# Rescheduling the last fed shared-expert tile at the end of the attention pipeline: slot tables, PSUM banks for its up projection, and early weight-split slots

A Trainium2 kernel in raw Bass, reviewed for correctness before it was run.

## The reference

~~~python
import numpy as np
import jax
import jax.numpy as jnp
def _softmax(x, axis=-1):
    return jax.nn.softmax(x, axis=axis)
def _gelu(x):
    return jax.nn.gelu(x, approximate=True)
def _silu(x):
    return jax.nn.silu(x)
def _sigmoid(x):
    return jax.nn.sigmoid(x)
def _layernorm(x, axis=-1, eps=1e-05):
    m = jnp.mean(x, axis=axis, keepdims=True)
    v = jnp.var(x, axis=axis, keepdims=True)
    return (x - m) / jnp.sqrt(v + eps)
def _scatter_add(tgt, idx, src, axis=0):
    return tgt.at[idx].add(src)
def _segment_sum(src, seg, n):
    return jax.ops.segment_sum(src, seg, n)
kernel_name = 'mk_seq_preln_d1_jaxref_r4_7b0c52'
def setup_inputs(seed: int=0):
    np.random.seed(seed)
    _w = jnp.asarray
    def _L0_attn_setup():
        import jax, jax.numpy as jnp
        import numpy as np
        HID = 256
        NH = 4
        HD = HID // NH
        KS = 4
        C = 64
        EPS = 1e-05
        B = 4
        L = 1024
        def _causal_dwconv(x, w):
            xc = jnp.moveaxis(x, 1, 2)
            y = jax.lax.conv_general_dilated(xc, w, window_strides=(1,), padding=[(w.shape[-1] - 1, 0)], dimension_numbers=('NCH', 'OIH', 'NCH'), feature_group_count=w.shape[0])
            return jnp.moveaxis(jax.nn.silu(y), 1, 2)
        def _forward(x, Wq, Wk, Wv, Wb, conv_q, conv_k, conv_v, g, Wo):
            Bx, Lx, _ = x.shape
            N = Lx // C
            q = _causal_dwconv(x @ Wq, conv_q).reshape(Bx, Lx, NH, HD)
            k = _causal_dwconv(x @ Wk, conv_k).reshape(Bx, Lx, NH, HD)
            v = _causal_dwconv(x @ Wv, conv_v).reshape(Bx, Lx, NH, HD)
            q = q / jnp.linalg.norm(q, axis=-1, keepdims=True)
            k = k / jnp.linalg.norm(k, axis=-1, keepdims=True)
            beta = jax.nn.sigmoid(x @ Wb)
            Q = q.reshape(Bx, N, C, NH, HD)
            K = k.reshape(Bx, N, C, NH, HD)
            V = v.reshape(Bx, N, C, NH, HD)
            bta = beta.reshape(Bx, N, C, NH, 1)
            Kb = K * bta
            Vb = V * bta
            A = jnp.einsum('bnihd,bnjhd->bnij', Kb, K)
            T0 = jnp.eye(C, dtype=x.dtype) - jnp.tril(A, -1)
            col = jnp.arange(C)
            def body(i, T):
                row = jax.lax.dynamic_slice_in_dim(T, i, 1, axis=2)[:, :, 0]
                acc = jnp.einsum('bnj,bnjc->bnc', row, T)
                new_row = jnp.where(col < i, row + acc, row)
                return jax.lax.dynamic_update_slice_in_dim(T, new_row[:, :, None, :], i, axis=2)
            T = jax.lax.fori_loop(1, C, body, T0)
            W = jnp.einsum('bnij,bnjhd->bnihd', T, Kb)
            U = jnp.einsum('bnij,bnjhd->bnihd', T, Vb)
            def chunk_step(S, inp):
                q_i, k_i, w_i, u0 = inp
                Sd = jnp.diagonal(S, axis1=-2, axis2=-1)
                u_i = u0 - w_i * Sd[:, None]
                o_inter = q_i * Sd[:, None]
                A_i = jnp.tril(jnp.einsum('bchd,bchd->bc', q_i, k_i))
                o_intra = A_i[:, :, None, None] * u_i
                S = S + jnp.einsum('bchd,bche->bhde', k_i, u_i)
                return (S, o_inter + o_intra)
            xs = tuple((jnp.moveaxis(a, 1, 0) for a in (Q, K, W, U)))
            S0 = jnp.zeros((Bx, NH, HD, HD), x.dtype)
            S, O = jax.lax.scan(chunk_step, S0, xs)
            o = jnp.moveaxis(O, 0, 1).reshape(Bx, Lx, NH, HD)
            o = o * jax.lax.rsqrt(jnp.mean(o * o, axis=-1, keepdims=True) + EPS) * g
            out = o.reshape(Bx, Lx, NH * HD) @ Wo
            return (out, S)
        def _reference_tuple_inner(x, Wq, Wk, Wv, Wb, conv_q, conv_k, conv_v, g, Wo):
            return _forward(x, Wq, Wk, Wv, Wb, conv_q, conv_k, conv_v, g, Wo)
        key = jax.random.key(seed)
        ks = jax.random.split(key, 9)
        return {'x': jax.random.normal(ks[0], (B, L, HID), jnp.float32), 'Wq': jax.random.normal(ks[1], (HID, HID), jnp.float32) * 0.02, 'Wk': jax.random.normal(ks[2], (HID, HID), jnp.float32) * 0.02, 'Wv': jax.random.normal(ks[3], (HID, HID), jnp.float32) * 0.02, 'Wb': jax.random.normal(ks[4], (HID, NH), jnp.float32) * 0.02, 'conv_q': jax.random.normal(ks[5], (HID, 1, KS), jnp.float32) * 0.5, 'conv_k': jax.random.normal(ks[6], (HID, 1, KS), jnp.float32) * 0.5, 'conv_v': jax.random.normal(ks[7], (HID, 1, KS), jnp.float32) * 0.5, 'g': jnp.ones((HD,), jnp.float32), 'Wo': jax.random.normal(ks[8], (HID, HID), jnp.float32) * 0.02}
    _L0_attn_in = _L0_attn_setup()
    def _L0_ffn_setup():
        import jax, jax.numpy as jnp
        import numpy as np
        D = 256
        F = 4 * D
        E = 8
        NS = 2
        TOP_K = 2
        B, S = (2, 256)
        key = jax.random.key(seed)
        ks = jax.random.split(key, 7)
        w = 1.0 / np.sqrt(D)
        wf = 1.0 / np.sqrt(F)
        return {'x': jax.random.normal(ks[0], (B, S, D), jnp.float32), 'centroids': jax.random.normal(ks[1], (E, D), jnp.float32) * w, 'routing_bias': jnp.zeros((E,), jnp.float32), 'Wfc_r': jax.random.normal(ks[2], (E, F, D), jnp.float32) * w, 'Wproj_r': jax.random.normal(ks[3], (E, D, F), jnp.float32) * wf, 'Wfc_sh': jax.random.normal(ks[4], (NS, F, D), jnp.float32) * w, 'Wproj_sh': jax.random.normal(ks[5], (NS, D, F), jnp.float32) * wf}
    _L0_ffn_in = _L0_ffn_setup()
    _d = {'L0_attn_x': _L0_attn_in['x'], 'L0_attn_Wq': _L0_attn_in['Wq'], 'L0_attn_Wk': _L0_attn_in['Wk'], 'L0_attn_Wv': _L0_attn_in['Wv'], 'L0_attn_Wb': _L0_attn_in['Wb'], 'L0_attn_conv_q': _L0_attn_in['conv_q'], 'L0_attn_conv_k': _L0_attn_in['conv_k'], 'L0_attn_conv_v': _L0_attn_in['conv_v'], 'L0_attn_g': _L0_attn_in['g'], 'L0_attn_Wo': _L0_attn_in['Wo'], 'L0_ffn_centroids': _L0_ffn_in['centroids'], 'L0_ffn_routing_bias': _L0_ffn_in['routing_bias'], 'L0_ffn_Wfc_r': _L0_ffn_in['Wfc_r'], 'L0_ffn_Wproj_r': _L0_ffn_in['Wproj_r'], 'L0_ffn_Wfc_sh': _L0_ffn_in['Wfc_sh'], 'L0_ffn_Wproj_sh': _L0_ffn_in['Wproj_sh']}
    _x0 = _d['L0_attn_x']
    _d['L0_attn_x'] = jax.random.normal(jax.random.fold_in(jax.random.key(seed), 1), (2, 2048, 256), dtype=_x0.dtype)
    del _x0
    return _d
def reference(L0_attn_x, L0_attn_Wq, L0_attn_Wk, L0_attn_Wv, L0_attn_Wb, L0_attn_conv_q, L0_attn_conv_k, L0_attn_conv_v, L0_attn_g, L0_attn_Wo, L0_ffn_centroids, L0_ffn_routing_bias, L0_ffn_Wfc_r, L0_ffn_Wproj_r, L0_ffn_Wfc_sh, L0_ffn_Wproj_sh):
    def _L0_attn_ref(x, Wq, Wk, Wv, Wb, conv_q, conv_k, conv_v, g, Wo):
        import jax, jax.numpy as jnp
        import numpy as np
        HID = 256
        NH = 4
        HD = HID // NH
        KS = 4
        C = 64
        EPS = 1e-05
        B = 4
        L = 1024
        def _causal_dwconv(x, w):
            xc = jnp.moveaxis(x, 1, 2)
            y = jax.lax.conv_general_dilated(xc, w, window_strides=(1,), padding=[(w.shape[-1] - 1, 0)], dimension_numbers=('NCH', 'OIH', 'NCH'), feature_group_count=w.shape[0])
            return jnp.moveaxis(jax.nn.silu(y), 1, 2)
        def _forward(x, Wq, Wk, Wv, Wb, conv_q, conv_k, conv_v, g, Wo):
            Bx, Lx, _ = x.shape
            N = Lx // C
            q = _causal_dwconv(x @ Wq, conv_q).reshape(Bx, Lx, NH, HD)
            k = _causal_dwconv(x @ Wk, conv_k).reshape(Bx, Lx, NH, HD)
            v = _causal_dwconv(x @ Wv, conv_v).reshape(Bx, Lx, NH, HD)
            q = q / jnp.linalg.norm(q, axis=-1, keepdims=True)
            k = k / jnp.linalg.norm(k, axis=-1, keepdims=True)
            beta = jax.nn.sigmoid(x @ Wb)
            Q = q.reshape(Bx, N, C, NH, HD)
            K = k.reshape(Bx, N, C, NH, HD)
            V = v.reshape(Bx, N, C, NH, HD)
            bta = beta.reshape(Bx, N, C, NH, 1)
            Kb = K * bta
            Vb = V * bta
            A = jnp.einsum('bnihd,bnjhd->bnij', Kb, K)
            T0 = jnp.eye(C, dtype=x.dtype) - jnp.tril(A, -1)
            col = jnp.arange(C)
            def body(i, T):
                row = jax.lax.dynamic_slice_in_dim(T, i, 1, axis=2)[:, :, 0]
                acc = jnp.einsum('bnj,bnjc->bnc', row, T)
                new_row = jnp.where(col < i, row + acc, row)
                return jax.lax.dynamic_update_slice_in_dim(T, new_row[:, :, None, :], i, axis=2)
            T = jax.lax.fori_loop(1, C, body, T0)
            W = jnp.einsum('bnij,bnjhd->bnihd', T, Kb)
            U = jnp.einsum('bnij,bnjhd->bnihd', T, Vb)
            def chunk_step(S, inp):
                q_i, k_i, w_i, u0 = inp
                Sd = jnp.diagonal(S, axis1=-2, axis2=-1)
                u_i = u0 - w_i * Sd[:, None]
                o_inter = q_i * Sd[:, None]
                A_i = jnp.tril(jnp.einsum('bchd,bchd->bc', q_i, k_i))
                o_intra = A_i[:, :, None, None] * u_i
                S = S + jnp.einsum('bchd,bche->bhde', k_i, u_i)
                return (S, o_inter + o_intra)
            xs = tuple((jnp.moveaxis(a, 1, 0) for a in (Q, K, W, U)))
            S0 = jnp.zeros((Bx, NH, HD, HD), x.dtype)
            S, O = jax.lax.scan(chunk_step, S0, xs)
            o = jnp.moveaxis(O, 0, 1).reshape(Bx, Lx, NH, HD)
            o = o * jax.lax.rsqrt(jnp.mean(o * o, axis=-1, keepdims=True) + EPS) * g
            out = o.reshape(Bx, Lx, NH * HD) @ Wo
            return (out, S)
        def _reference_tuple_inner(x, Wq, Wk, Wv, Wb, conv_q, conv_k, conv_v, g, Wo):
            return _forward(x, Wq, Wk, Wv, Wb, conv_q, conv_k, conv_v, g, Wo)
        return _reference_tuple_inner(x, Wq, Wk, Wv, Wb, conv_q, conv_k, conv_v, g, Wo)[0]
    def _L0_ffn_ref(x, centroids, routing_bias, Wfc_r, Wproj_r, Wfc_sh, Wproj_sh):
        import jax, jax.numpy as jnp
        import numpy as np
        D = 256
        F = 4 * D
        E = 8
        NS = 2
        TOP_K = 2
        B, S = (2, 256)
        raw = jnp.einsum('bsd,ed->bse', x, centroids)
        routing_scores = jax.nn.sigmoid(raw)
        balanced = jax.nn.sigmoid(raw + routing_bias)
        _, top_idx = jax.lax.top_k(balanced, TOP_K)
        gathered = jnp.take_along_axis(routing_scores, top_idx, axis=-1)
        top_w = jax.nn.softmax(gathered, axis=-1)
        combine = jnp.sum(jax.nn.one_hot(top_idx, E, dtype=x.dtype) * top_w[..., None], axis=-2)
        h_sh = jax.nn.gelu(jnp.einsum('bsd,nfd->bsnf', x, Wfc_sh), approximate=False)
        shared_out = jnp.einsum('bsnf,ndf->bsd', h_sh, Wproj_sh)
        h_r = jax.nn.gelu(jnp.einsum('bsd,efd->bsef', x, Wfc_r), approximate=False)
        expert_out = jnp.einsum('bsef,edf->bsed', h_r, Wproj_r)
        routed_out = jnp.einsum('bsed,bse->bsd', expert_out, combine)
        return x + shared_out + routed_out
    x = L0_attn_x
    x = x + _L0_attn_ref(_layernorm(x, axis=-1), L0_attn_Wq, L0_attn_Wk, L0_attn_Wv, L0_attn_Wb, L0_attn_conv_q, L0_attn_conv_k, L0_attn_conv_v, L0_attn_g, L0_attn_Wo)
    x = x + _L0_ffn_ref(_layernorm(x, axis=-1), L0_ffn_centroids, L0_ffn_routing_bias, L0_ffn_Wfc_r, L0_ffn_Wproj_r, L0_ffn_Wfc_sh, L0_ffn_Wproj_sh)
    return x
_drawn_inputs = setup_inputs
def setup_inputs(seed=0):
    import zlib
    import numpy as np
    out = dict(_drawn_inputs(seed))
    spreads = {'L0_attn_g': (1.0, 0.2), 'L0_ffn_routing_bias': (0.0, 0.1)}
    factors = {}
    for name, (base, spread) in spreads.items():
        noise = np.random.default_rng([zlib.crc32(name.encode()), seed]).standard_normal(out[name].shape)
        drawn = base * np.exp(spread * noise) if base else spread * noise
        out[name] = jnp.asarray(drawn.astype(out[name].dtype))
    for name, factor in factors.items():
        out[name] = (out[name] * factor).astype(out[name].dtype)
    return out
~~~

## The kernel before

This version passed the check below.

Parts that the change does not touch are left out, as marked.

~~~python
from contextlib import ExitStack
import numpy as np
import concourse.bass as bass
from concourse import mybir
ALU = mybir.AluOpType
ACT = mybir.ActivationFunctionType
F32 = mybir.dt.float32
F16 = mybir.dt.float16
I32 = mybir.dt.int32
AX_X = mybir.AxisListType.X
P = 128
BATCH, SEQ, D = 2, 2048, 256
TOK = BATCH * SEQ
NH, HD = 4, 64
CH = 64
TAPS = 4
EPS = 1e-5
DB = D // P
GRP = 512
GT = GRP // P
GROUPS = TOK // GRP
ROUNDS = GROUPS // BATCH
GCH = GRP // CH
LEVELS = 6
FF = 1024
FB = FF // P
N_SH, N_RT, TOPK = 2, 8, 2
SLOTS = N_SH + N_RT
PIECE = 1024
PIECES = 2 * DB * FF // PIECE
SH_PIECES = N_SH * PIECES
RT_PIECES = N_RT * PIECES
CONSTS_MADE = 2 + 2 * BATCH
CONSTS_IN = 16 * 10
ROUTE_IN = 9
PROJ = 4 * DB
PROJ_ORDER = (2, 3, 6, 7, 4, 5, 0, 1)
CONV_ORDER = (2, 3, 4, 5, 0, 1)
XT = 256
SLOTS_A = 16
XB = XT // P
X_TILES = TOK // XT
TTOK = TOK // P
FULL_TILES = TOK * TOPK // XT
PAIR_TILES = N_RT * P // XT
R_TILES = FULL_TILES + PAIR_TILES
IDX_COLS = R_TILES * XB
X_SCALE = 256.0
W_SCALE = 256.0
H_SCALE = 64.0
def row_tile(n, h):
    return (SEQ // XT) * (n % BATCH) + (GRP // XT) * (n // BATCH) + h
FED = 7
FED_ROWS = [row_tile(n, 0) for n in range(FED)]
REST_ROWS = [row_tile(n, 1) for n in range(FED)] + [row_tile(n, h) for n in range(FED, GROUPS) for h in range(GRP // XT)]
EARLY = 5
FINAL = len(REST_ROWS) - EARLY
G_EARLY, G_ROUTED = FED, FED + EARLY
G_FINAL = G_ROUTED + R_TILES
U_EARLY, U_ROUTED = N_SH * FED, N_SH * (FED + EARLY)
U_FINAL = U_ROUTED + R_TILES
PEELED = 8
L_TILES = R_TILES + N_SH * FINAL
TABLE_STEPS = (2, 4)
LANE_TILES = 8
LANES_HOT = TTOK // LANE_TILES
EP = 16
ROUTER_AT = (0, GROUPS + 3)
ROUTER_STEPS = {0: (2,), 1: (3,), 2: (5,), 3: (4,), 4: (6,)}
CONST_ROOM = RT_PIECES * PIECE - 2 * GRP
EARLY_AT = {(slot, t): (SLOTS_A // 2) * (t - GROUPS - 1) + slot // 2
            for t in (GROUPS + 1, GROUPS + 2) for slot in range(1, SLOTS_A, 2)}
LOADS = [1, 1, 1, 2, 1, 2, 2, 2, 2, 2]
TABLE_PIECE = RT_PIECES - 8
TABLE_ROOM = TABLE_PIECE * PIECE
assert EP + sum(LOADS) == RT_PIECES and len(LOADS) == N_SH * EARLY
def pieces_of(k):
    return range(EP + sum(LOADS[:k]), EP + sum(LOADS[:k + 1]))
class Ring:
    def __init__(self, banks, fills, sem_full, sem_empty):
        self.banks, self.fills = banks, fills
        self.at = {name: i for i, (name, _) in enumerate(fills)}
        self.sem_full, self.sem_empty = sem_full, sem_empty
        self.count = {e: sum(o == e for _, o in fills) for e in sem_empty}
        self.rank = [sum(o == e for _, o in fills[:i]) for i, (_, e) in enumerate(fills)]
    def bank(self, name):
        return self.banks[self.at[name] % len(self.banks)]
    def full(self, n, name):
        return self.sem_full, n * len(self.fills) + self.at[name] + 1
    def empty(self, n, name):
        i = self.at[name]
        e = self.fills[i][1]
        return self.sem_empty[e], n * self.count[e] + self.rank[i] + 1
# ... lines 94 to 100 left out
FRONT_FILLS = (
    [(f"proj{m}", "act") for m in PROJ_ORDER[:6]]
    + [("ssq", "act"), (f"proj{PROJ_ORDER[6]}", "act")]
    + [(f"tokK{h}", "dve") for h in range(2)]
    + [(f"proj{PROJ_ORDER[7]}", "act")]
    + [(f"KT{d}", "act") for d in range(DB)]
    + [("AT", "dve"), ("edges", "act"), ("X", "act")]
)
BACK_FILLS = (
    [("Y1", "act"), ("Z1", "dve")]
    + [(f"{w}{s - (w == 'XT')}", "dve" if w == "Z" else "act") for s in range(2, LEVELS) for w in ("Y", "XT", "Z")]
)
TAIL_FILLS = (
    [(f"ZK{d}", "dve") for d in range(DB)]
    + [("corr", "dve"), ("oss", "dve")]
    + [(f"rms{d}", "dve") for d in range(DB)]
    + [(f"attn{h}", "dve") for h in range(2)]
    + [(f"x2nT{d}", "act") for d in range(DB)]
    + [("logits", "dve")]
)
AHEAD_FILLS = [(f"xnT{d}", "dve") for d in range(DB)]
DOWN_SLOTS = {1: (0, 0), 3: (0, 1), 5: (1, 0), 6: (1, 1)}
UP_SLOT = SLOTS_A - 4 * N_SH
class Tile:
    def __init__(self, g, rows=None, k=None, half=None):
        self.g, self.rows, self.k, self.half = g, rows, k, half
    @property
    def routed(self):
        return self.rows is None
    @property
    def i(self):
        return self.g - G_ROUTED
    @property
    def par(self):
        return self.k if self.half is not None else self.g % 2
    @property
    def turn(self):
        return self.g - G_EARLY
    @property
    def stores(self):
        return self.g // 2 if self.g < G_ROUTED else (G_ROUTED + self.g - G_FINAL) // 2
    @property
    def scatters(self):
        return self.half - G_ROUTED // 2 if self.half is not None else self.i // 2
# ... lines 145 to 155 left out
    def loaded(self):
        return self.shared() - sum(g % 2 == self.par for g in range(FED))
def fed_tile(n):
    return Tile(n, FED_ROWS[n])
def early_tile(v):
# ... lines 161 to 168 left out
def late_units(eng, turn, up, down, between=None, spare=None, looped=L_TILES):
# ... lines 170 to 172 left out
    def step(k):
        if k + 1 < len(units):
            up(*units[k + 1])
        if k + 2 < len(units) and units[k + 2][1] == 0:
            turn(units[k + 2][0])
        down(*units[k])
        if spare and k + 1 < len(LOADS):
            spare(k + 1)
        if between:
# ... lines 182 to 196 left out
ACC_ROWS = FED_ROWS + REST_ROWS[:EARLY]
assert G_ROUTED % 2 == 0 and R_TILES % 2 == 0
SUM_UNITS = range(2, N_SH * FINAL + 1)
PER_SUM = G_ROUTED // (len(SUM_UNITS) - 1)
assert PER_SUM * (len(SUM_UNITS) - 1) == G_ROUTED
def sums_at(u):
    own = [("final", u // N_SH - 1)] if u % N_SH == 0 else []
    kept = range(PER_SUM * (u - 2), min(PER_SUM * (u - 1), G_ROUTED))
    return own + [("acc", q) for q in kept]
SUMS = [s for u in SUM_UNITS for s in sums_at(u)]
# ... lines 207 to 209 left out
SCATTER_LAG = 4
def run_attention(front, back, tail, ahead, down=None, up=None, extra=None, lead=False):
    for t in range(GROUPS + 4):
        for slot in range(SLOTS_A):
            own = ((back, t - 2, GROUPS), (tail, t - 3, GROUPS), (front, t - 1, GROUPS), (ahead, t, GROUPS))
            fed = ((down, t - 5, FED), (up, t - 4, FED))
            for stage, n, last in (fed + own if lead else own + fed):
                if stage and 0 <= n < last:
                    stage(slot, n, n % BATCH)
            if extra:
                extra(slot, t)
SPLIT_AT = [(8, 1), (9, 1), (13, 1), (14, 1), (8, 2), (9, 2), (13, 2), (14, 2)]
def build(nc, x, w_proj, conv_w, g_col, w_o, cent, bias, w_ffn,
          ident, lvl_masks, eye2, head_sel, head_ones, block_tri, row_iota, tile_iota, pref, lane_iota, col_iota, tok_base, part_iota, out):
    ctx = ExitStack()
    with ctx:
        def sb(name, shape, dt=F32):
            return ctx.enter_context(nc.sbuf_tensor(name, shape, dt))
        def sem(name):
            return ctx.enter_context(nc.semaphore(name))
        base_d = nc.dram_tensor("base_d", (TOK, D), F32).ap()
        x2n_d = nc.dram_tensor("x2n_d", (TOK, D), F32).ap()
        acc_d = nc.dram_tensor("acc_d", (TOK, D), F32).ap()
        yt_d = nc.dram_tensor("yt_d", (TOK * TOPK + IDX_COLS * P, D), F32).ap()
        W = sb("W", [P, SLOTS * PIECES, 2, PIECE], F16)
# ... lines 235 to 320 left out
        CT = early(LEVELS - 1, GT, P)
        Y, room = carve(arena, CONST_ROOM, (GT, P))
        AT = Y
# ... lines 324 to 340 left out
        ZB = early(DB, GRP)
# ... lines 342 to 344 left out
        PR = early(2, DB, GCH)
# ... lines 346 to 370 left out
        ps = ctx.enter_context(nc.psum_tensor("ps", [P, 8, 512], F32))
# ... lines 372 to 432 left out
        h_high = sem("h_high")
        h_low = sem("h_low")
        down_done = sem("down_done")
        y_out = sem("y_out")
# ... lines 437 to 450 left out
        cols_tagged = sem("cols_tagged")
        table_done = sem("table_done")
        idx_ready = sem("idx_ready")
        dst_ready = sem("dst_ready")
        x_gathered = [sem(f"x_gathered{b}") for b in range(2)]
        gath_copied = sem("gath_copied")
        acc_in = [sem(f"acc_in{b}") for b in range(len(ACC_ROWS))]
        y_in = [sem(f"y_in{b}") for b in range(len(SUMS))]
        combined = sem("combined")
        acc_out = sem("acc_out")
        kept = sem("kept")
        passed = sem("passed")
        fr = Ring([ps[:, b, :] for b in (0, 1)], FRONT_FILLS, sem("front_full"),
                  {"act": sem("front_act"), "dve": sem("front_dve")})
        bk = Ring([ps[:, b, :] for b in (2, 3)], BACK_FILLS, sem("back_full"),
                  {"act": sem("back_act"), "dve": sem("back_dve")})
        tl = Ring([ps[:, b, :] for b in (4, 7)], TAIL_FILLS, sem("tail_full"),
                  {"act": sem("tail_act"), "dve": sem("tail_dve")})
        ah = Ring([ps[:, 7, :]], AHEAD_FILLS, sem("ahead_full"), {"dve": sem("ahead_dve")})
        rank_bank = ps[:, 7, :]
        turn_bank = ps[:, 4, :]
        assert XB == 2 and SLOTS_A - UP_SLOT == 4 * N_SH
        def up_bank(n, c):
            return ps[:, 5 + c % 2, :] if isinstance(n, int) and n < U_EARLY else ps[:, c, :]
        def down_bank(b):
            return ps[:, 5 + b, :]
        def tokens(ap, n):
            return ap[(n % BATCH) * SEQ + (n // BATCH) * GRP:(n % BATCH) * SEQ + (n // BATCH + 1) * GRP, :].rearrange(
                "(k p) d -> p k d", p=P)
        def rows_of(ap, t):
            return ap[bass.ds(t * XT, XT), :].rearrange("(k p) d -> p k d", p=P)
        def piece(n, half):
            return W[:, n:n + 1, half, :]
        def weight(slot, k, half, cols):
            if isinstance(slot, int):
                return W[:, slot * PIECES + k, half, cols]
            return W[:, bass.ds(slot + k, 1), half, cols].rearrange("p a n -> p (a n)")
        def x_there(t):
            if t.routed:
                return x_gathered[t.par], 16 * XB * (t.half - G_ROUTED // 2 - (G_ROUTED % 2) * (1 - t.par) + 1 if t.half is not None
                                                    else t.i // 2 + 1)
            return x_loaded[t.par], 16 * t.loaded()
        def conv_at(m, b):
            return (QT[b], Kr, VT[b])[m // DB][:, m % DB]
        def edge(a, b):
# ... lines 496 to 501 left out
        def _(sp):
# ... lines 503 to 522 left out
            def load_base(t):
                if t.g >= 2:
                    before = t.g - 2 if t.g < G_FINAL + 2 else None
                    if t.g < G_ROUTED:
                        sp.wait_ge(y_out, N_SH * before + 1)
                    elif before is not None:
                        sp.wait_ge(y_out, U_ROUTED)
                    else:
# ... lines 531 to 546 left out
            PIECES_AT = {(6, 0): range(0, 4), (6, 1): range(4, 7), (6, 2): range(7, 8), (6, 3): range(8, 9),
                         (7, 0): range(9, 12), (7, 1): range(12, 15), (7, 2): range(15, 16)}
            for n in range(GROUPS):
                b = n % BATCH
                if n:
                    sp.wait_ge(tokens_out[1 - b], 32 * ((n + 1) // 2))
                sp.dma_start(xr, tokens(x, n)).then_inc(xr_in[b], 16)
                if n == GROUPS - 1:
                    sp.wait_ge(xn_ready, GT * GROUPS)
                    load_tile(early_tile(0))
                    load_tile(early_tile(1))
                    sp.wait_ge(*bk.full(GROUPS - 1, f"Z{LEVELS - 1}"))
                    for dst, src in ((scr["rc"], block_tri), (scr["prefc"], pref), (scr["biasc"], bias),
                                     (scr["kc"], row_iota), (scr["tc"], tile_iota), (scr["lanec"], lane_iota),
                                     (scr["colc"], col_iota), (scr["tilec"], tok_base), (scr["partc"], part_iota)):
                        sp.dma_start(dst, src).then_inc(route_in, 16)
                if 0 <= n - 1 < FED:
                    load_base(fed_tile(n - 1))
                for p in PIECES_AT.get((n, 0), ()):
                    load_piece(p)
                if 0 <= n - 2 < FED:
                    store_acc(fed_tile(n - 2))
                for p in PIECES_AT.get((n, 1), ()):
                    load_piece(p)
# ... lines 571 to 631 left out
        def _(pool):
# ... lines 633 to 639 left out
            def front(slot, n, b):
# ... lines 641 to 643 left out
                if slot == 9:
                    pool.wait_ge(at_kept, n + 1)
                    if n:
                        pool.wait_ge(*bk.full(n - 1, f"Y{LEVELS - 1}"))
                    for s in range(1, LEVELS):
                        pool.tensor_tensor(CT[:, s - 1], AT, masks[:, s].unsqueeze(1).to_broadcast([P, GT, P]),
# ... lines 650 to 738 left out
        def _(act):
            act.wait_ge(consts_made, CONSTS_MADE)
            act.wait_ge(const_in, CONSTS_IN)
            for a in range(DB):
                act.activation(wp[:, 0, a], wp_stage[:, a], ACT.Copy, scale=W_SCALE).then_inc(wp_high, 1)
            def put(ring, n, name, dst):
                act.wait_ge(*ring.full(n, name))
                act.copy(dst, ring.bank(name)).then_inc(ring.empty(n, name)[0], 1)
            def front(slot, n, b):
                def silu(m):
# ... lines 749 to 806 left out
                if slot == 9:
                    act.wait_ge(*fr.full(n, "AT"))
                    if n:
                        act.wait_ge(*bk.full(n - 1, f"Z{LEVELS - 1}"))
                    act.copy(AT.rearrange("p k t -> p (k t)"), fr.bank("AT")).then_inc(at_kept, 1)
                if slot == 10:
                    act.wait_ge(*fr.full(n, "edges"))
# ... lines 814 to 817 left out
            def back(slot, n, b):
                if slot < 10 and slot % 2 == 0:
                    s = slot // 2 + 1
                    put(bk, n, f"Y{s}", Y.rearrange("p k t -> p (k t)"))
                    if s > 1:
                        put(bk, n, f"XT{s - 1}", XTr.rearrange("p k t -> p (k t)"))
            def tail(slot, n, b):
                if slot == 1:
# ... lines 826 to 844 left out
                if slot == 13:
                    for d in range(DB):
                        put(tl, n, f"x2nT{d}", x2nT[:, d])
                if slot == 14 and n < FED:
                    act.wait_ge(*tl.empty(n, f"x2nT{DB - 1}"))
                    if n >= 2:
                        act.wait_ge(up_done, 4 * N_SH * (n - 1))
                    act.activation(xs[n % 2][:, 0], x2nT[:, :, 0:XT], ACT.Copy, scale=X_SCALE).then_inc(fed_high, 1)
            def ahead(slot, n, b):
                if slot == 8:
                    act.wait_ge(nmr_ready, n + 1)
                    if n:
                        act.wait_ge(*fr.full(n - 1, "tokK1"))
                        act.wait_ge(*ah.full(n - 1, "xnT1"))
                    for k in range(GT):
                        act.activation(xn[:, k], xl[:, k], ACT.Identity, bias=nmr[:, k:k + 1],
                                       scale=rstd[:, k:k + 1]).then_inc(xn_ready, 1)
                if slot in (10, 11):
                    d = slot - 10
                    act.wait_ge(*ah.full(n, f"xnT{d}"))
                    act.activation(xnT[:, 0, d], ah.bank(f"xnT{d}"), ACT.Copy, scale=X_SCALE).then_inc(xnT_high, 1)
            def gelu(n, c):
                act.wait_ge(up_done, 4 * n + c + 1)
                act.activation(up_bank(n, c), up_bank(n, c), ACT.Gelu,
                               scale=1.0 / (X_SCALE * W_SCALE)).then_inc(gelu_done, 1)
            def high(n, b, c):
                act.wait_ge(gelu_done, 4 * n + c + 1)
                act.activation(hs[b][:, 0, 2 * c:2 * c + 2].rearrange("p f t -> p (f t)"), up_bank(n, c),
                               ACT.Copy, scale=H_SCALE).then_inc(h_high, 1)
            def up_piece(slot, n, b):
                if slot >= UP_SLOT:
                    e, c = divmod(slot - UP_SLOT, 4)
                    u = N_SH * n + e
                    gelu(u, c)
                    if c == 0 and u >= 2:
                        act.wait_ge(down_done, u - 1)
                    high(u, e, c)
            def split_piece(slot, t):
                for p in range(SH_PIECES):
                    if (slot, t) == SPLIT_AT[p]:
                        act.wait_ge(w_in[p % 2], 16 * (p // 2 + 1))
                        act.activation(piece(p, 0), wstage[:, p % 2:p % 2 + 1, :], ACT.Copy, scale=W_SCALE).then_inc(w_high, 1)
            def split_high(p):
                act.wait_ge(rw_in[p % 2], 16 * (p // 2 + 1))
                if p == 0:
                    act.wait_ge(*fr.full(GROUPS - 1, "X"))
                    act.wait_ge(edges_kept, 2 * GROUPS)
                if p == EP // 2:
                    act.wait_ge(*bk.full(GROUPS - 1, f"Z{LEVELS - 1}"))
                    act.wait_ge(tt_ready, GROUPS)
                    act.wait_ge(masked, (LEVELS - 1) * GROUPS)
                    act.wait_ge(v_products, GROUPS - 1)
                    act.wait_ge(o_ready, GROUPS - 1)
                if p == TABLE_PIECE:
                    act.wait_ge(picked, 1)
                act.activation(piece(SH_PIECES + p, 0), wstage[:, p % 2:p % 2 + 1, :], ACT.Copy,
                               scale=W_SCALE).then_inc(rw_high, 1)
            def extras(slot, t):
                split_piece(slot, t)
                if (slot, t) in EARLY_AT:
                    split_high(EARLY_AT[slot, t])
                if (slot, t) == ROUTER_AT:
                    act.wait_ge(kept, 1)
# ... lines 908 to 937 left out
        def _(pe):
            pe.wait_ge(consts_made, CONSTS_MADE)
            pe.wait_ge(const_in, CONSTS_IN)
            def fill(ring, n, name):
                if n or ring.at[name] >= len(ring.banks):
                    pe.wait_ge(*ring.free(n, name))
                return ring.bank(name)
            def by_tile(ring, n, name, product):
                to = fill(ring, n, name)
                for k in range(GT):
                    last = product(to[:, k * P:(k + 1) * P], k)
                last.then_inc(ring.sem_full, 1)
            def turn_back(ring, n, name, src, d):
                by_tile(ring, n, name, lambda to, k: pe.transpose(to, src[:, k, d * P:(d + 1) * P], idt[:]))
            def turn_out(ring, n, name, src, h):
                to = fill(ring, n, name)
                for k in range(2):
                    for d in range(DB):
                        last = pe.transpose(to[:, k * D + d * P:k * D + (d + 1) * P],
                                            src[:, d, (2 * h + k) * P:(2 * h + k + 1) * P], idt[:])
                last.then_inc(ring.sem_full, 1)
            def head_sums(dst, src):
                for k in range(GT):
# ... lines 961 to 965 left out
            def front(slot, n, b):
                def project(m):
                    to = fill(fr, n, f"proj{m}")
                    parts = [(d, hw, hx) for d in range(DB) for hw, hx in ((0, 0), (0, 1), (1, 0))]
                    for q, (d, hw, hx) in enumerate(parts):
                        last = pe.matmul(to, wp[:, hw, d, m * P:(m + 1) * P], xnT[:, hx, d],
                                         start=(q == 0), stop=(q == len(parts) - 1))
# ... lines 973 to 1015 left out
            def back(slot, n, b):
                if slot < 10:
                    s = slot // 2 + 1
                    if slot % 2 == 0:
                        if s == 1:
                            pe.wait_ge(masked, (LEVELS - 1) * (n + 1))
                            pe.wait_ge(*fr.empty(n, "X"))
                        else:
                            pe.wait_ge(*bk.empty(n, f"Z{s - 1}"))
                        by_tile(bk, n, f"Y{s}", lambda to, k: pe.matmul(to, CT[:, s - 1, k], X[b][:, k], start=True, stop=True))
                        if s > 1:
                            by_tile(bk, n, f"XT{s - 1}", lambda to, k: pe.transpose(to, X[b][:, k], idt[:]))
                    else:
                        pe.wait_ge(*bk.empty(n, f"Y{s}"))
                        if s > 1:
                            pe.wait_ge(*bk.empty(n, f"XT{s - 1}"))
                        by_tile(bk, n, f"Z{s}", lambda to, k: pe.matmul(to, XTr[:, k], Y[:, k], start=True, stop=True))
            def tail(slot, n, b):
                if slot == 0:
                    pe.wait_ge(tt_ready, n + 1)
                    for d in range(DB):
                        if d == 1 and not n:
                            pe.wait_ge(*ah.empty(2, "xnT1"))
                        by_tile(tl, n, f"ZK{d}", lambda to, k: pe.matmul(
# ... lines 1040 to 1065 left out
                if slot == 12:
                    pe.wait_ge(x2n_ready, GT * (n + 1))
                    for d in range(DB):
                        if d == 1:
                            pe.wait_ge(*ah.empty(min(n + 3, GROUPS - 1), "xnT1"))
                        turn_back(tl, n, f"x2nT{d}", x2n, d)
                if slot == 14:
# ... lines 1073 to 1087 left out
            def up_part(n, c, slot, x_halves):
                for f in range(2):
                    cols = slice((2 * c + f) * P, (2 * c + f + 1) * P)
                    parts = [(d, hw, hx) for d in range(DB) for hw, hx in ((0, 0), (0, 1), (1, 0))]
                    for q, (d, hw, hx) in enumerate(parts):
                        last = pe.matmul(up_bank(n, c)[:, f * XT:(f + 1) * XT], weight(slot, d, hw, cols), x_halves[:, hx, d],
                                         start=(q == 0), stop=(q == len(parts) - 1))
                last.then_inc(up_done, 1)
            def up_pair(n, c, slots, x_halves):
                for f in range(2):
                    cols = slice((2 * c + f) * P, (2 * c + f + 1) * P)
                    parts = [(d, hw, hx) for d in range(DB) for hw, hx in ((0, 0), (0, 1), (1, 0))]
                    for k, slot in enumerate(slots):
                        for q, (d, hw, hx) in enumerate(parts):
                            last = pe.matmul(up_bank(n, c)[:, f * XT + k * P:f * XT + (k + 1) * P], weight(slot, d, hw, cols),
                                             x_halves[:, hx, d, k * P:(k + 1) * P], start=(q == 0), stop=(q == len(parts) - 1))
                last.then_inc(up_done, 1)
            def down_part(b, c, slot):
                parts = [(f, hh, hw) for f in range(FB) for hh, hw in ((0, 0), (0, 1), (1, 0))]
                for q, (f, hh, hw) in enumerate(parts):
                    cols = slice(f % 4 * D, (f % 4 + 1) * D)
                    last = pe.matmul(down_bank(b)[:, c * D:(c + 1) * D], hs[b][:, hh, f, c * P:(c + 1) * P],
                                     weight(slot, DB + f // 4, hw, cols), start=(q == 0), stop=(q == len(parts) - 1))
                return last
            def up_piece(slot, n, b):
                if slot >= UP_SLOT:
                    e, c = divmod(slot - UP_SLOT, 4)
                    u = N_SH * n + e
                    if slot == UP_SLOT:
                        if not n:
                            pe.wait_ge(w_split, SH_PIECES)
                        pe.wait_ge(fed_low, n + 1)
                    if e == 0 and c < 2 and n:
                        pe.wait_ge(y_out, N_SH * (n - 1) + c + 1)
                    elif 4 * u + c >= 2:
                        pe.wait_ge(h_low, 4 * u + c - 1)
                    up_part(u, c, e, xs[n % 2])
            def down_piece(slot, n, b):
                if slot in DOWN_SLOTS:
                    e, c = DOWN_SLOTS[slot]
                    if c == 0:
                        pe.wait_ge(h_low, 4 * N_SH * n + 4 + 3 + e)
                    last = down_part(e, c, e)
                    if c == XB - 1:
                        last.then_inc(down_done, 1)
            def rank_rows():
                pe.wait_ge(kept, 1)
                pe.wait_ge(mask_ready, 1)
                maskf = scr["mask"].rearrange("p t e -> p (t e)")
                pe.matmul(rank_bank[:, 0:TTOK * N_RT], scr["rc"][:, 0], maskf, start=True, stop=True)
                pe.matmul(rank_bank[:, TTOK * N_RT:2 * TTOK * N_RT], scr["rc"][:, 1], maskf,
                          start=True, stop=True).then_inc(ranked, 1)
            run_attention(front, back, tail, ahead, down=down_piece, up=up_piece, lead=True)
            def table(c):
                pe.wait_ge(lanes_hot, LANES_HOT * (c + 1))
                pe.wait_ge(cols_hot, c + 1)
                for q in range(TTOK):
                    last = pe.matmul(rank_bank[:, 0:2 * IDX_COLS].rearrange("p (a n) -> p a n", a=2), scr["laneh"][:, q], scr["colh"][:, :, q],
                                     start=(c == 0 and q == 0), stop=(c == TOPK - 1 and q == TTOK - 1))
                last.then_inc(table_done, 1)
            def turn(t):
                pe.wait_ge(*x_there(t))
                if not isinstance(t.g, int) or t.turn:
                    pe.wait_ge(x_low, t.turn)
                for d in range(DB):
                    for c in range(XB):
                        last = pe.transpose(turn_bank[:, d * XT + c * P:d * XT + (c + 1) * P],
                                            xg[t.par][:, c, d * P:(d + 1) * P], idt[:])
                last.then_inc(x_turned, 1)
# ... lines 1157 to 1161 left out
            def paired(t):
                return t.routed and isinstance(t.g, int) and t.i < PAIR_TILES
            def up(t, e):
                n = t.unit(e)
                if t.routed and isinstance(t.g, int) and t.i == 0:
                    pe.wait_ge(routed, 1 + N_SH)
                    pe.wait_ge(rw_low, RT_PIECES)
# ... lines 1169 to 1172 left out
                for c in range(4):
                    pe.wait_ge(h_low, 4 * n + (c - 3))
                    if paired(t):
                        up_pair(n, c, slots, xs[t.par])
                    else:
                        up_part(n, c, slots[0], xs[t.par])
            def down(t, e):
                n, b = t.unit(e), t.unit_par(e)
                slots = pair_slots[t.i] if paired(t) else [slot_of(t, e)] * XB
                pe.wait_ge(h_low, 4 * n + 4)
                pe.wait_ge(y_out, n - 1)
                for c in range(XB):
# ... lines 1185 to 1194 left out
        def _(dve):
# ... lines 1196 to 1220 left out
            def front(slot, n, b):
# ... lines 1222 to 1258 left out
                if slot == 9:
                    dve.wait_ge(at_kept, n + 1)
                    dve.tensor_tensor(XTr, fr.bank("AT").rearrange("p (k t) -> p k t", k=GT),
                                      masks[:, 0].unsqueeze(1).to_broadcast([P, GT, P]), ALU.mult).then_inc(fr.empty(n, "AT")[0], 1)
                    dve.wait_ge(*fr.empty(n, "AT"))
                    dve.tensor_tensor(XTr, XTr, idt[:].unsqueeze(1).to_broadcast([P, GT, P]), ALU.add).then_inc(x0t_ready, 1)
                if slot == 14:
# ... lines 1266 to 1270 left out
            def back(slot, n, b):
                if slot < 10 and slot % 2:
                    s = slot // 2 + 1
                    dve.wait_ge(*bk.full(n, f"Z{s}"))
                    dve.tensor_tensor(flat(X[b]), flat(X[b]), bk.bank(f"Z{s}"), ALU.add).then_inc(bk.empty(n, f"Z{s}")[0], 1)
                    if s == LEVELS - 1:
                        dve.wait_ge(*bk.empty(n, f"Z{s}"))
                        dve.scalar_tensor_tensor(X[b], X[b], 3.0, minus2i.unsqueeze(1).to_broadcast([P, GT, P]),
                                                 ALU.mult, ALU.add).then_inc(tt_ready, 1)
            def tail(slot, n, b):
# ... lines 1281 to 1365 left out
                if slot == 14:
                    dve.wait_ge(*tl.full(n, "logits"))
                    at = b * (TTOK // BATCH) + GT * it
                    dve.tensor_copy(logits[:, at:at + GT, :],
                                    tl.bank("logits")[:, 0:GT * N_RT].rearrange("p (k e) -> p k e", e=N_RT)).then_inc(tl.empty(n, "logits")[0], 1)
                    if n < FED:
                        dve.wait_ge(fed_high, n + 1)
                        dve.scalar_tensor_tensor(xs[n % 2][:, 1], x2nT[:, :, 0:XT], X_SCALE, xs[n % 2][:, 0],
                                                 ALU.mult, ALU.subtract).then_inc(fed_low, 1)
            def ahead(slot, n, b):
# ... lines 1376 to 1384 left out
                    dve.scalar_tensor_tensor(xnT[:, 1, d], ah.bank(f"xnT{d}"), X_SCALE, xnT[:, 0, d],
                                             ALU.mult, ALU.subtract).then_inc(ah.empty(n, f"xnT{d}")[0], 1)
            def low(n, b, c):
                dve.wait_ge(h_high, 4 * n + c + 1)
                hi, lo = (hs[b][:, q, 2 * c:2 * c + 2].rearrange("p f t -> p (f t)") for q in range(2))
                dve.scalar_tensor_tensor(lo, up_bank(n, c), H_SCALE, hi, ALU.mult, ALU.subtract).then_inc(h_low, 1)
            def y_shared(t, e):
                n, b = t.unit(e), t.unit_par(e)
                dve.wait_ge(down_done, n + 1)
                if e == 0:
                    dve.wait_ge(base_in[t.par], 16 * t.shared())
                    if G_FINAL <= t.g < G_FINAL + 2:
                        dve.wait_ge(y_scattered[t.par], 16 * XB * (R_TILES // 2))
                    elif t.g >= 2:
                        dve.wait_ge(y_stored[t.par], 16 * t.stores)
                else:
                    dve.wait_ge(y_out, n)
                flat = lambda a: a.rearrange("p k d -> p (k d)")
                dve.scalar_tensor_tensor(flat(yo[t.par]), down_bank(b), 1.0 / (H_SCALE * W_SCALE),
                                         flat(bt[t.par] if e == 0 else yo[t.par]), ALU.mult, ALU.add).then_inc(y_out, 1)
            def up_piece(slot, n, b):
                if slot >= UP_SLOT:
                    e, c = divmod(slot - UP_SLOT, 4)
                    low(N_SH * n + e, e, c)
            def down_piece(slot, n, b):
                if slot in DOWN_SLOTS and DOWN_SLOTS[slot][1] == XB - 1:
                    y_shared(fed_tile(n), DOWN_SLOTS[slot][0])
            def split_piece(slot, t):
                for p in range(SH_PIECES):
                    if (slot, t) == SPLIT_AT[p]:
                        dve.wait_ge(w_high, p + 1)
                        dve.scalar_tensor_tensor(piece(p, 1), wstage[:, p % 2:p % 2 + 1, :], W_SCALE, piece(p, 0),
                                                 ALU.mult, ALU.subtract).then_inc(w_split, 1)
            r = scr
            step = [0]
            def then(ins, s=route):
                step[0] += 1
                ins.then_inc(route, 1)
                dve.wait_ge(route, step[0])
            def over_tiles(a):
                return a.unsqueeze(1).to_broadcast([P, TTOK, a.shape[-1]])
            def over_experts(a):
                return a.unsqueeze(2).to_broadcast([P, a.shape[-1], N_RT])
            def pick(hot):
                then(dve.tensor_reduce(r["m"], r["bl"], AX_X, ALU.max))
                then(dve.tensor_tensor(r["tmp"], r["bl"], over_experts(r["m"]), ALU.is_equal))
                then(dve.tensor_tensor(r["tmp"], r["tmp"], over_tiles(r["prefc"]), ALU.mult))
                then(dve.tensor_reduce(r["mx"], r["tmp"], AX_X, ALU.max))
# ... lines 1433 to 1435 left out
            def router(part):
                if part == 0:
                    dve.wait_ge(*tl.empty(GROUPS - 1, "logits"))
                    dve.sem_inc(kept, 1)
                    dve.wait_ge(route_in, 16 * ROUTE_IN)
# ... lines 1441 to 1447 left out
                if part == 1:
# ... lines 1449 to 1454 left out
                    then(dve.tensor_reduce(r["nb"], r["cmp"], AX_X, ALU.add))
                    then(dve.tensor_scalar(r["used"], r["nb"], float(XT), None, ALU.mult))
                    then(dve.tensor_tensor(r["half"], r["inc"][:, TTOK - 1, :], r["used"], ALU.is_gt))
                    full, halves = r["ends"][:, 0:N_RT], r["ends"][:, N_RT:2 * N_RT]
# ... lines 1459 to 1463 left out
                    then(dve.tensor_tensor(r["start"], r["tb"], r["nb"], ALU.subtract))
                    then(dve.tensor_scalar(r["start"], r["start"], float(XT), None, ALU.mult))
                    then(dve.tensor_tensor(r["shift"], halves, r["half"], ALU.subtract))
                    then(dve.tensor_tensor(r["shift"], r["shift"], full, ALU.subtract))
# ... lines 1468 to 1474 left out
                if part == 2:
                    for c, hot in enumerate(("oh1", "oh2")):
                        then(dve.tensor_tensor(r["tmp"], r[hot], r["pos"], ALU.mult))
                        then(dve.tensor_reduce(r["s12"][:, c], r["tmp"], AX_X, ALU.add))
# ... lines 1479 to 1616 left out
def laid_out(i):
# ... lines 1618 to 1624 left out
    return {
# ... lines 1626 to 1628 left out
        "g_col": split(np.tile(i["L0_attn_g"], NH)[:, None])[:, :, 0],
# ... lines 1630 to 1634 left out
_ORDER = ["x", "w_proj", "conv_w", "g_col", "w_o", "cent", "bias", "w_ffn",
          "ident", "lvl_masks", "eye2", "head_sel", "head_ones", "block_tri", "row_iota", "tile_iota", "pref", "lane_iota", "col_iota", "tok_base", "part_iota"]
def kernel(**inputs):
# ... lines 1638 to 1641 left out
    args = [nc.dram_tensor(f"in_{n}", arrays[n].shape, mybir.dt.from_np(arrays[n].dtype), kind="ExternalInput").ap()
            for n in _ORDER]
    out = nc.dram_tensor("out", (TOK, D), F32, kind="ExternalOutput").ap()
# ... lines 1645 to 1649 left out
~~~

## The change

The last tile fed to the shared experts (`n == FED - 1`) runs its up projection after the front and back stages have finished, so four PSUM banks lie idle. The change moves units 12 and 13 from banks 5 and 6 to banks 0–3. That lets unit 12 start at slots 2 and 3 without waiting for the previous tile's outputs to leave banks 5 and 6. Both halves of tile 5's first down projection are pulled into slot 1 so that `hs[0]` is free in time, and the early routed-weight splits move to less crowded slots.

~~~diff
--- before.py
+++ after.py
@@ -68,9 +68,10 @@
 ROUTER_AT = (0, GROUPS + 3)
 ROUTER_STEPS = {0: (2,), 1: (3,), 2: (5,), 3: (4,), 4: (6,)}
 CONST_ROOM = RT_PIECES * PIECE - 2 * GRP
 EARLY_AT = {(slot, t): (SLOTS_A // 2) * (t - GROUPS - 1) + slot // 2
-            for t in (GROUPS + 1, GROUPS + 2) for slot in range(1, SLOTS_A, 2)}
+            for t in (GROUPS + 1,) for slot in range(1, SLOTS_A, 2)}
+EARLY_AT |= {(slot, GROUPS + 2): SLOTS_A // 2 + q for q, slot in enumerate((4, 5, 6, 7, 10, 11, 13, 15))}
 LOADS = [1, 1, 1, 2, 1, 2, 2, 2, 2, 2]
 TABLE_PIECE = RT_PIECES - 8
 TABLE_ROOM = TABLE_PIECE * PIECE
 assert EP + sum(LOADS) == RT_PIECES and len(LOADS) == N_SH * EARLY
@@ -118,10 +119,17 @@
     + [(f"x2nT{d}", "act") for d in range(DB)]
     + [("logits", "dve")]
 )
 AHEAD_FILLS = [(f"xnT{d}", "dve") for d in range(DB)]
-DOWN_SLOTS = {1: (0, 0), 3: (0, 1), 5: (1, 0), 6: (1, 1)}
-UP_SLOT = SLOTS_A - 4 * N_SH
+DOWN_SLOTS = {1: ((0, 0),), 3: ((0, 1),), 5: ((1, 0),), 6: ((1, 1),)}
+DOWN_SLOTS_TAIL = {1: ((0, 0), (0, 1)), 5: ((1, 0),), 6: ((1, 1),)}
+Y_SLOTS = {3: 0, 6: 1}
+UP_SLOTS = {SLOTS_A - 4 * N_SH + 4 * e + c: ((e, c),) for e in range(N_SH) for c in range(4)}
+UP_SLOTS_TAIL = {2: ((0, 0), (0, 1)), 3: ((0, 2), (0, 3)), 8: ((1, 0),), 9: ((1, 1),), 10: ((1, 2),), 11: ((1, 3),)}
+def downs(slot, n):
+    return (DOWN_SLOTS_TAIL if n == FED - 2 else DOWN_SLOTS).get(slot, ())
+def ups(slot, n):
+    return (UP_SLOTS_TAIL if n == FED - 1 else UP_SLOTS).get(slot, ())
 class Tile:
     def __init__(self, g, rows=None, k=None, half=None):
         self.g, self.rows, self.k, self.half = g, rows, k, half
     @property
@@ -468,11 +476,11 @@
                   {"act": sem("tail_act"), "dve": sem("tail_dve")})
         ah = Ring([ps[:, 7, :]], AHEAD_FILLS, sem("ahead_full"), {"dve": sem("ahead_dve")})
         rank_bank = ps[:, 7, :]
         turn_bank = ps[:, 4, :]
-        assert XB == 2 and SLOTS_A - UP_SLOT == 4 * N_SH
+        assert XB == 2
         def up_bank(n, c):
-            return ps[:, 5 + c % 2, :] if isinstance(n, int) and n < U_EARLY else ps[:, c, :]
+            return ps[:, 5 + c % 2, :] if isinstance(n, int) and n < U_EARLY - N_SH else ps[:, c, :]
         def down_bank(b):
             return ps[:, 5 + b, :]
         def tokens(ap, n):
             return ap[(n % BATCH) * SEQ + (n // BATCH) * GRP:(n % BATCH) * SEQ + (n // BATCH + 1) * GRP, :].rearrange(
@@ -871,10 +879,9 @@
                 act.wait_ge(gelu_done, 4 * n + c + 1)
                 act.activation(hs[b][:, 0, 2 * c:2 * c + 2].rearrange("p f t -> p (f t)"), up_bank(n, c),
                                ACT.Copy, scale=H_SCALE).then_inc(h_high, 1)
             def up_piece(slot, n, b):
-                if slot >= UP_SLOT:
-                    e, c = divmod(slot - UP_SLOT, 4)
+                for e, c in ups(slot, n):
                     u = N_SH * n + e
                     gelu(u, c)
                     if c == 0 and u >= 2:
                         act.wait_ge(down_done, u - 1)
@@ -1109,23 +1116,28 @@
                     last = pe.matmul(down_bank(b)[:, c * D:(c + 1) * D], hs[b][:, hh, f, c * P:(c + 1) * P],
                                      weight(slot, DB + f // 4, hw, cols), start=(q == 0), stop=(q == len(parts) - 1))
                 return last
             def up_piece(slot, n, b):
-                if slot >= UP_SLOT:
-                    e, c = divmod(slot - UP_SLOT, 4)
+                for e, c in ups(slot, n):
                     u = N_SH * n + e
-                    if slot == UP_SLOT:
+                    if (e, c) == (0, 0):
                         if not n:
                             pe.wait_ge(w_split, SH_PIECES)
                         pe.wait_ge(fed_low, n + 1)
-                    if e == 0 and c < 2 and n:
+                    if n == FED - 1:
+                        if e == 0:
+                            ring, kept_act, kept_dve = (fr, "X", "AT") if c < 2 else (bk, f"XT{LEVELS - 2}", f"Z{LEVELS - 1}")
+                            pe.wait_ge(*ring.empty(GROUPS - 1, kept_act))
+                            pe.wait_ge(*ring.empty(GROUPS - 1, kept_dve))
+                        else:
+                            pe.wait_ge(h_low, 4 * (u - 1) + c + 1)
+                    elif e == 0 and c < 2 and n:
                         pe.wait_ge(y_out, N_SH * (n - 1) + c + 1)
                     elif 4 * u + c >= 2:
                         pe.wait_ge(h_low, 4 * u + c - 1)
                     up_part(u, c, e, xs[n % 2])
             def down_piece(slot, n, b):
-                if slot in DOWN_SLOTS:
-                    e, c = DOWN_SLOTS[slot]
+                for e, c in downs(slot, n):
                     if c == 0:
                         pe.wait_ge(h_low, 4 * N_SH * n + 4 + 3 + e)
                     last = down_part(e, c, e)
                     if c == XB - 1:
@@ -1402,14 +1414,13 @@
                 flat = lambda a: a.rearrange("p k d -> p (k d)")
                 dve.scalar_tensor_tensor(flat(yo[t.par]), down_bank(b), 1.0 / (H_SCALE * W_SCALE),
                                          flat(bt[t.par] if e == 0 else yo[t.par]), ALU.mult, ALU.add).then_inc(y_out, 1)
             def up_piece(slot, n, b):
-                if slot >= UP_SLOT:
-                    e, c = divmod(slot - UP_SLOT, 4)
+                for e, c in ups(slot, n):
                     low(N_SH * n + e, e, c)
             def down_piece(slot, n, b):
-                if slot in DOWN_SLOTS and DOWN_SLOTS[slot][1] == XB - 1:
-                    y_shared(fed_tile(n), DOWN_SLOTS[slot][0])
+                if slot in Y_SLOTS:
+                    y_shared(fed_tile(n), Y_SLOTS[slot])
             def split_piece(slot, t):
                 for p in range(SH_PIECES):
                     if (slot, t) == SPLIT_AT[p]:
                         dve.wait_ge(w_high, p + 1)
~~~

## The check

The check is the build for the chip, then a run in the instruction-level simulator with its race detector on. The run must end, and the outputs must be finite and agree with the reference within bounds. The ways it can end:

A. it passes
B. a data race: two accesses to the same memory (SBUF, PSUM or DRAM) that nothing orders, a PSUM bank conflict among them
C. a semaphore race: a wait that different increments can meet, or an increment or clear that is not ordered with a wait and can change what the wait sees
D. deadlock or hang: instructions wait on each other for ever, whether the build finds the cycle, the simulator stops, or the run times out
E. NaN or inf turns up in an output or on the way
F. wrong values: finite, but they differ from the reference by more than the check allows
G. a read of memory that was never written or still holds another tile's data, or an access out of bounds
H. the build refuses the kernel: no space, an operand or instruction that the hardware rules do not allow, or a check of the builder such as low-precision accumulation
I. the chip stops the program with an error

## The review, before the run

With `GROUPS = 8` and `FED = 7`, front 7 runs at t=8, back 7 at t=9, and tail 7 at t=10. Up 6 and down 5 also run at t=10, and down 6 runs at t=11. Only units 12 and 13 change banks, because `U_EARLY - N_SH = 12`.

**Banks 0–3 taken over by unit 12.**
- FRONT_FILLS has 16 entries. `edges` (index 14) is last in bank 0 and `X` (15) is last in bank 1. Both count on `front_act`, and X is the last count (7·13+13 = 104), so waiting for X covers edges. The DVE wait on `AT` is 7·3+3 = 24.
- BACK_FILLS has 14 entries. `XT4` (12) is last in bank 2 and `Z5` (13) is last in bank 3. The waits are 72 on act and 40 on dve.
- Every one of these counts is reached. Tail 7's slot 0 already waits `tt_ready`, so none of them can block.

**Unit 13 over unit 12.** `pe.wait_ge(h_low, 4 * (u - 1) + c + 1)` gives 49..52, exactly the `low(12, c)` that last reads bank c. Unit 14 in the late code waits `4 * n + (c - 3)` = 53..56, which is `low(13, c)`. PE, ACT and DVE share one `up_bank`, so they agree on the banks.

**hs buffers.** `high(12, 0)` waits `down_done >= 11`. PE finishes down of unit 10 at slot 1, before the slot 2 use. `high(13, 0)` waits 12, met at slot 6 before slot 8. DVE's low half follows through `h_high`.

**Banks 5 and 6 at down 6: least trusted.** Up 6 used to wait on `y_out`, and that ordered down 6 after `y_shared` of tile 5. The direct wait is gone, and `down_piece` waits only for `h_low` 55 and 56.
- Bank 5: `y_shared(5, 1)` itself does `dve.wait_ge(y_out, n)` with n=11. DVE therefore knows unit 10's read is finished before it issues `low(13, 2)`, which is increment 55.
- Bank 6: unit 11's read is at DVE slot 6, and `low(13, 3)` is at slot 11 in program order. The Trainium skill page on PSUM describes the VectorE queue as strict FIFO.
- There also appears to be a semaphore chain. SP issues `store_acc(fed_tile(5))`, whose body is left out but which must need `y_out` 12, before the `(7, 1)` pieces. Piece 12 then passes through `rw_in` and `rw_high` to the split at slot 10, before `low(13, 3)`.

**Order of counters.** `UP_SLOTS_TAIL` visits (0,0)..(0,3), (1,0)..(1,3) in order, so `up_done`, `gelu_done`, `h_high` and `h_low` keep their numbering. `DOWN_SLOTS_TAIL` keeps four parts and two `down_done` increments. `Y_SLOTS` reproduces the old DVE slots 3 and 6.

**Deadlock.**
- PE at slots 2 and 3 waits only on t≤9 work: `fed_low >= 7` comes from t=9 slot 14. Down 5 needs `h_low` 47 and 48, from t=9.
- Unit 13 at slots 8–11 needs lows from slots 2 and 3.
- PE leads with fed work. The ACT and DVE stage order is left out, and a cycle would need ACT's tail at slot 2 or 3 to depend on DVE's tail in the same slot with opposite orders.

**EARLY_AT.** It still has sixteen entries, p = 0..15 in order. Pieces 8–15 now sit at slots 4,5,6,7,10,11,13,15 against 1,3,…,15 before, so none is earlier. The arena guards at `p == EP // 2` are unchanged. On SP, piece 10 needs piece 8's low at slot 4, and piece 12 needs piece 10's at slot 6 plus `y_out` 12, also at slot 6. Piece 14 needs piece 12's at slot 10. No visible cycle.

**xs.** xs[0] is written at t=9. Its next writer is a later early tile, and `up_done` counts are unchanged.

**Values, space, shapes.** The matmuls, their start flags and their sums are the same. Each bank is fully written before gelu. No new allocation is made, and each up part still fills one bank.

Chances: A 0.87, B 0.05, C 0.01, D 0.04, E 0.005, F 0.01, G 0.005, H 0.01, I 0.00.

Forecast: A.

## The result

The version failed with a data race.

~~~text
PsumBankConflict: PSUM bank conflict (core 0): PE WRITE(ps) and the earlier DVE READ(ps) both use PSUM bank 4, partitions 0-31, and nothing orders them: the earlier instruction is DVE instruction #715 and engine PE is only synchronized with DVE instructions through #712. Two engines may not access one 2048-byte PSUM bank within the same 32-partition quadrant at the same time, reads included and whether or not their bytes overlap (here partitions 0-127 on DVE and 0-127 on PE): the bank is one single-ported RAM per partition and the hardware does not arbitrate. On trn2 the NEFF runs to completion and NRT reports TRAINIUM_NC_ERROR_TYPE_PSUM_COLLISION (NRT_EXEC_COMPLETED_WITH_ERR, code 1004), a colliding read can return corrupted data and a colliding Activation or DVE write is mostly dropped; measured for every pairing of a PE write, an Activation read or write and a DVE read or write in one block, clean across quadrants and across banks. Order the two with a semaphore wait, or put them on different banks. (neuron-cc's scheduler fences such pairs, in a pass concourse does not run; Tile serializes the accesses to each PSUM bank.)
Prior Instruction I-15155 : DVE TensorCopy wait:S[tail_full]>=88 out=[dt.float32@logits_set+224:[[256, 128], [1, 32]]] in=[dt.float32@ps_set+2048:[[4096, 128], [1, 32]]]  update:S[tail_dve]++1
Current Instruction I-6119 :  PE Matmult wait:S[x_loaded1]>=16 out=[dt.float32@ps_set+2048:[[4096, 128], [1, 128]]] in=[dt.float32@idt_set:[[128, 128], [1, 128]], dt.float32@late_room_set+512:[[8192, 128], [1, 128]]] start_tensor_calc=True stop_tensor_calc=True is_transpose=True tile_size=(128, 128) tile_position=(0, 0) 
~~~

## The repair

A later version passed the same check. Against the failing version:

~~~diff
--- before.py
+++ after.py
@@ -1153,18 +1153,20 @@
             def table(c):
                 pe.wait_ge(lanes_hot, LANES_HOT * (c + 1))
                 pe.wait_ge(cols_hot, c + 1)
                 for q in range(TTOK):
                     last = pe.matmul(rank_bank[:, 0:2 * IDX_COLS].rearrange("p (a n) -> p a n", a=2), scr["laneh"][:, q], scr["colh"][:, :, q],
                                      start=(c == 0 and q == 0), stop=(c == TOPK - 1 and q == TTOK - 1))
                 last.then_inc(table_done, 1)
             def turn(t):
                 pe.wait_ge(*x_there(t))
+                if isinstance(t.g, int) and not t.turn:
+                    pe.wait_ge(*tl.empty(GROUPS - 1, "logits"))
                 if not isinstance(t.g, int) or t.turn:
                     pe.wait_ge(x_low, t.turn)
                 for d in range(DB):
                     for c in range(XB):
                         last = pe.transpose(turn_bank[:, d * XT + c * P:d * XT + (c + 1) * P],
                                             xg[t.par][:, c, d * P:(d + 1) * P], idt[:])
                 last.then_inc(x_turned, 1)
             def slot_of(t, e):
                 if t.routed:
~~~

## Why

**The two accesses.** The tail ring uses banks 4 and 7: `tl = Ring([ps[:, b, :] for b in (4, 7)], TAIL_FILLS, ...`. TAIL_FILLS has 11 entries, and `logits` has index 10, so it falls in the ring's first bank, bank 4. For group 7 its full count is 7·11 + 10 + 1 = 88. That is the tool's `wait:S[tail_full]>=88`, so the DVE read is the logits copy of tail 7, at t=10, slot 14.

The PE write is the first transpose of the first early tile. `turn_bank = ps[:, 4, :]` is the same bank, and `ps_set+2048` is 4·512 elements. The tile has g = 7 and therefore par 1, which fits `wait:S[x_loaded1]>=16`. Its `t.turn` is 0, so `turn` skips the `x_low` wait and waits only for its input load. SP issues that load in its `n == GROUPS - 1` pass: the visible wait just before it is `sp.wait_ge(xn_ready, GT * GROUPS)`, which ACT's `ahead` meets at t=7. It says nothing about tail 7.

**What ordered them before.** `turn` is used after `run_attention` on PE, so down 6 (t=11) comes before it. Its second unit, 13, waits for `h_low` at 4·2·6 + 4 + 3 + 1 = 56. That increment is `low(13, 3)`. In the old table unit 13's part 3 stood at slot 8 + 4 + 3 = 15 of t=10. DVE had already passed the logits copy at slot 14, so the wait for 56 covered that copy as well. Nobody had written this order down as a wait on bank 4.

**What the change did.** UP_SLOTS_TAIL puts `(1, 3)` at slot 11. The wait value 56 is the same, but its increment now comes before slot 14. After down 6, PE knows nothing about the logits copy. The tool reports this: the copy is DVE #715, and PE is synchronized "only … through #712".

**The repair.** It adds, for the first turn only, `pe.wait_ge(*tl.empty(GROUPS - 1, "logits"))`. Nine of the 11 tail fills are released by DVE, so the count is 7·9 + 8 + 1 = 72 on `tail_dve`. The logits copy itself posts it (`update:S[tail_dve]++1`). This is a true cure: PE waits for completion of the attention pipeline's last reader of bank 4.

The guard `not t.turn` suffices because later turns wait on `x_low`, and PE runs them after the first. The earlier user of that bank in the group, `x2nT0`, was overwritten by the logits fill, whose own ring wait is meant to cover it (`free` is left out). The wait added no cycle: the copy depends on a fill that PE issued earlier, and the later version ran to its end. Both added lines belong to the repair; nothing in it is unrelated. The slot tables, the move to banks 0–3 and the EARLY_AT table are kept by the passing version as they were.

**Not settled.** The output does not say which DVE instruction #712 is, or by which wait PE reached it. It must be `low(13, 3)` or something later. The body of `late_units`, which issues the first `turn`, is only partly shown. The run stopped at this conflict, but the later version passed with these lines alone.

## On a chip

It could do harm on a chip: by the Trainium skill's page "PSUM — Partial Sum Buffer", a TensorE write and a VectorE read that meet in one bank and quadrant raise `PSUM_COLLISION` (status 1004) and the reader mostly gets wrong data, which here would be router logits. Even without meeting in the same cycle, the transpose covers the columns the copy reads, so a late copy would take transposed tokens. No run shows whether down 6 leaves enough time for the copy to finish first.

## The review in hindsight

The review checked banks 0–3, 5 and 6 and never listed bank 4. It came close: it named `h_low` 55 and 56 as all that `down_piece` waits for, and noted that "`low(13, 3)` is at slot 11 in program order". It used that only to show that unit 11's read at slot 6 comes earlier. It did not ask which DVE work between slot 11 and the old slot 15 PE used to be ordered after by the same wait.

The statement that "`up_done`, `gelu_done`, `h_high` and `h_low` keep their numbering" was right, but it does not show that the order against other work is kept. The numbers stayed, but the place of the increment moved.

The printed code was enough to find the place, though the lines between `run_attention` and the first `turn` are only partly shown. `tl` is built on banks `(4, 7)`, `turn_bank = ps[:, 4, :]`, the logits copy is at `slot == 14`, and the first `turn` waits only on `x_there(t)`. Asking what orders the first write of `turn_bank` after the last `tl` read would have led to the `h_low` 56 wait, and from there to slot 11. The place that the review marked as least trusted was banks 5 and 6 at down 6, not bank 4.

## What to carry to other kernels

When work moves earlier in an engine's program, list every wait on the semaphores it increments. An unchanged count can now vouch for less of that engine's work, and an access that leaned on the old position may lose its order.
For each PSUM bank that changes user between phases, find each other engine's last access in the old phase and a wait that covers that access's completion. This includes banks that the change does not mention.
A first-trip exemption from a wait, such as `t.turn` being 0 here, is one place to look for an order that was only incidental.
